# A change to a kernel

A Trainium2 kernel in raw Bass. Each change is traced through the code before it is run; then its result is given, and at the end why.

## The inputs

From the reference program:

~~~python
kernel_name = 'mk_flamingo_gated_d1_seqx_r4_0f1a32'
~~~

The reference program's inputs, by name, type and shape:

~~~text
x: float32 [2, 1024, 256]
ctx_1024: float32 [2, 77, 256]
g_xattn: float32 [1]
g_ffn: float32 [1]
L0_xattn_Wq: float32 [256, 256]
L0_xattn_bq: float32 [256]
L0_xattn_Wk: float32 [256, 256]
L0_xattn_bk: float32 [256]
L0_xattn_Wv: float32 [256, 256]
L0_xattn_bv: float32 [256]
L0_xattn_Wo: float32 [256, 256]
L0_xattn_bo: float32 [256]
L0_ffn_w_gate: float32 [704, 256]
L0_ffn_w_up: float32 [704, 256]
L0_ffn_w_down: float32 [256, 704]
~~~

## The kernel

This version passes the check below. Parts that the changes do not touch are left out, as marked.

~~~python
from contextlib import ExitStack
import numpy as np
import concourse.bass as bass
from concourse import mybir
F32 = mybir.dt.float32
F32R = mybir.dt.float32r
BF16 = mybir.dt.bfloat16
ALU = mybir.AluOpType
ACT = mybir.ActivationFunctionType
AX = mybir.AxisListType
P = 128
B, L, D = 2, 1024, 256
S = 77
NH, HD = 16, 16
I = 704
BLK = 16
KC = D // P
TILES = B * L // P
HPC = P // HD
GH = 4
# ... lines 21 to 28 stand in the diff
HC = (I + P - 1) // P
# ... lines 30 to 33 left out
XQ_AT = 7
# ... lines 35 to 51 stand in the diff
            return st.enter_context(nc.sbuf_tensor(name, shape, dt))
        def sem(name):
            return st.enter_context(nc.semaphore(name))
# ... lines 55 to 61 stand in the diff
        wo = sb("wo", [P, KC, D])
# ... lines 63 to 69 left out
        tg = sb("tg", [P, 2])
        mhalf = sb("mhalf", [P, 1])
        eps = sb("eps", [P, 1])
        below1 = sb("below1", [P, 1])
# ... lines 74 to 80 stand in the diff
        kTl = sb("kTl", [P, KC, B * S])
        kh = sb("kh", [P, B, KC, HPC * S], F32R)
        kl = sb("kl", [P, B, KC, HPC * S], F32R)
# ... lines 84 to 103 left out
        negmax = sb("negmax", [P, 2, NH])
# ... lines 105 to 111 stand in the diff
        ve2 = sb("ve2", [P, 2])
# ... lines 113 to 134 left out
        psG = [st.enter_context(nc.psum_tensor(f"psG{b}", [P, 512], F32)) for b in range(2)]
        psT = [st.enter_context(nc.psum_tensor(f"psT{b}", [P, 512], F32)) for b in range(2)]
        psO = [st.enter_context(nc.psum_tensor(f"psO{b}", [P, 512], F32)) for b in range(2)]
        X_PAIRS = [0, 1, 2, 4, TILES // 2]
        l_x = [sem(f"l_x{k}") for k in range(len(X_PAIRS) - 1)]
        l_first = sem("l_first")
        (l_ctx, l_ident, l_wk, l_wq, l_wv, l_wo, l_vmask, l_bk, l_gates, l_bq, l_kmask, l_bv, l_bo, l_gate, l_up,
         l_down) = [sem(n) for n in ("l_ctx", "l_ident", "l_wk", "l_wq", "l_wv", "l_wo", "l_vmask", "l_bk", "l_gates",
                                     "l_bq", "l_kmask", "l_bv", "l_bo", "l_gate", "l_up", "l_down")]
        (s_fill, s_const, s_rows, s_cT, s_cTs, s_kT, s_kTs, s_ksp, s_kl, s_v, s_vs, s_vr, s_vb, s_tg,
         s_gbo) = [sem(n) for n in ("s_fill", "s_const", "s_rows", "s_cT", "s_cTs", "s_kT", "s_kTs", "s_ksp",
                                    "s_kl", "s_v", "s_vs", "s_vr", "s_vb", "s_tg", "s_gbo")]
        s_kh = [sem(f"s_kh{b}") for b in range(B)]
        (w_max, w_scale, w_inv, w_a, w_c, w_t, w_r, w_q, w_T, w_hi, w_lo, w_dT, w_ds) = [
            sem(n) for n in ("w_max", "w_scale", "w_inv", "w_a", "w_c", "w_t", "w_r", "w_q", "w_T", "w_hi",
                             "w_lo", "w_dT", "w_ds")]
# ... lines 151 to 159 stand in the diff
        PARTS = [(j * JW, j * JW + w, range(j * JW // P, (j * JW + w + P - 1) // P)) for j, w in enumerate(JS)]
        z_step = [sem(f"z_step{k}") for k in range(len(PARTS))]
        z_c, z_q, z_hT, z_hTs = [sem(n) for n in ("z_c", "z_q", "z_hT", "z_hTs")]
        c_xT, c_hi, c_lo, c_gu, c_th, c_t1, c_h = [sem(n) for n in ("c_xT", "c_hi", "c_lo", "c_gu", "c_th", "c_t1", "c_h")]
        (d_max, d_scale, d_inv, d_hr, d_a, d_c, d_cb, d_t, d_r, d_q, d_hT, d_hTs, d_dn, d_out, d_st) = [
            sem(n) for n in ("d_max", "d_scale", "d_inv", "d_hr", "d_a", "d_c", "d_cb", "d_t", "d_r", "d_q", "d_hT", "d_hTs",
# ... lines 166 to 168 left out
        def done(eng, s, per, n, k=None):
            if not isinstance(n, int) or n >= 0:
                eng.wait_ge(s, per * n + (per if k is None else k))
# ... lines 172 to 174 left out
        def free(eng, *readers):
            for s, per, n, k in readers:
                if live(n):
                    return done(eng, s, per, n, k)
        def just(i, k):
            return isinstance(i, int) and i == k
# ... lines 181 to 253 left out
        def _(act):
# ... lines 255 to 280 left out
            def weights_hi(t):
                k, lo, hi = W_BANKS[t]
                act.wait_ge(w_T, t + 1)
                for r0, r1, to in w_parts(lo, hi):
                    ins = act.activation(wgh[:, k, to:to + r1 - r0], psG[t % 2][:, r0 - lo:r1 - lo], ACT.Copy)
                ins.then_inc(w_hi, 1)
            def weights_down(t):
                act.wait_ge(w_dT, t + 1)
                full = min(2, I // P - 2 * t)
                ins = act.activation(wdT[:, 2 * t:2 * t + full, :].rearrange("p c n -> p (c n)"),
                                     psG[t % 2][:, 0:full * D], ACT.Copy)
                if full < 2:
                    ins = act.activation(wdT[0:I % P, 2 * t + 1, :], psG[t % 2][0:I % P, D:2 * D], ACT.Copy)
                ins.then_inc(w_ds, 1)
            def exps(n, p, g):
# ... lines 296 to 305 stand in the diff
            def xn_out(n, p):
                done(act, q_xnT, 1, n)
                done(act, q_q, 1, n - 2)
                act.activation(xnT[:, p], psT[1][:, 0:KC * P], ACT.Copy).then_inc(q_xnTs, 1)
            def q_rounded(n, p):
                if just(n, 0):
# ... lines 312 to 314 left out
                for k in range(KC):
                    act.activation(qh[:, p, k], psO[0][:, k * P:(k + 1) * P], ACT.Identity,
                                   bias=bqc[:, k:k + 1]).then_inc(q_hi, 1)
            def probs_out(n, p, part):
                a, m = [(0, 4), (4, 4), (8, 2)][part]
                bank = psT[1] if part == 2 else psT[0]
                done(act, b_pT, 3, n, part + 1)
# ... lines 322 to 331 stand in the diff
                act.activation(xqh[:, p].rearrange("p k t -> p (k t)"), psT[0][:, 0:KC * P], ACT.Copy).then_inc(c_hi, 1)
# ... lines 333 to 359 left out
            def head():
# ... lines 361 to 375 left out
                weights_c(1)
# ... lines 377 to 386 stand in the diff
                exps(1, 1, 2)
# ... lines 388 to 390 left out
                weights_hi(3)
# ... lines 392 to 402 stand in the diff
                xn_out(4, 0)
                weights_hi(4)
                weights_hi(5)
# ... lines 406 to 415 stand in the diff
                weights_down(0)
# ... lines 417 to 422 stand in the diff
                weights_down(2)
# ... lines 424 to 430 stand in the diff
                x_magic(1)
# ... lines 432 to 434 left out
                q_rounded(6, 0)
# ... lines 436 to 447 stand in the diff
                tanh(1, 1, 2)
# ... lines 449 to 453 left out
                exps(6, 0, 1)
# ... lines 455 to 465 stand in the diff
                tanh(2, 0, 2)
                h_out(1, 1, 0)
                h_out(1, 1, 1)
            def iteration(i, par):
                pq, ps, pb, pc, pd = [(par + k) % 2 for k in (1, 0, 1, 0, 1)]
                x_magic(i - 2 - LAG)
                xn_out(i + 1, pq)
                probs_out(i - 1, pb, 1)
# ... lines 474 to 484 stand in the diff
                h_out(i - 3 - LAG, pd, 0)
# ... lines 486 to 488 left out
            def tail():
                xn_out(14, 0)
                x_magic(9)
# ... lines 492 to 504 stand in the diff
                h_out(8, 0, 1)
# ... lines 506 to 510 left out
                x_magic(11)
# ... lines 512 to 522 stand in the diff
# ... lines 523 to 527 left out
# ... lines 528 to 538 stand in the diff
# ... lines 539 to 544 left out
# ... lines 545 to 553 stand in the diff
# ... lines 554 to 586 left out
        def _(dve):
            dve.memset(ones[:, :], 1.0).then_inc(s_fill, 1)
            dve.memset(probs[:, :, NH * S:], 0.0).then_inc(s_fill, 1)
            dve.memset(hq[:, :, I:], 0.0).then_inc(s_fill, 1)
            dve.memset(wdT[I % P:, HC - 1, :], 0.0).then_inc(s_fill, 1)
            def context_out():
                dve.wait_ge(s_cT, 1)
                dve.tensor_copy(ctxT[:, :, :, :].rearrange("p k b s -> p (k b s)"),
                                psT[0][:, 0:KC * B * S]).then_inc(s_cTs, 1)
# ... lines 596 to 602 stand in the diff
                for k in range(KC):
                    dve.tensor_scalar(kT[:, k], psT[1][:, k * B * S:(k + 1) * B * S], bkc[:, k:k + 1], 0.25, ALU.add,
                                      ALU.mult).then_inc(s_kTs, 1)
# ... lines 606 to 611 left out
            def keys(b):
                dve.wait_ge(s_ksp, 1)
                dve.wait_ge(l_kmask, 16)
                for k in range(KC):
                    ins = dve.tensor_tensor(kh[:, b, k].rearrange("p (h s) -> p h s", s=S),
                                            kTh[:, k, b * S:(b + 1) * S].bitcast(F32).unsqueeze(1).to_broadcast([P, HPC, S]),
                                            kmask[:, :].unsqueeze(2).to_broadcast([P, HPC, S]), ALU.mult)
                ins.then_inc(s_kh[b], 1)
# ... lines 620 to 628 stand in the diff
# ... lines 629 to 634 left out
                dve.tensor_reduce(m, blocks(wraw[:, at:at + w]), AX.X, ALU.max,
# ... lines 636 to 755 left out
            def gate_bias():
                dve.wait_ge(s_tg, 1)
                dve.wait_ge(l_bo, 16)
                dve.tensor_scalar(gbo[:, :], bo_b[:, :], tg[:, 0:1], None, ALU.mult).then_inc(s_gbo, 1)
            def x_lo(n, p):
                done(dve, c_hi, 1, n)
# ... lines 762 to 775 stand in the diff
                dve.scalar_tensor_tensor(out=Xt(n), in0=psO[0][:, 0:D], scalar=tg[:, 0:1], in1=Xt(n), op0=ALU.mult,
                                         op1=ALU.add).then_inc(b_x1, 1)
            def x1_stats(n, p):
                done_apart(dve, b_x1, 1, n, 2 + p)
                dve.bn_stats(st2[:, p], Xt(n)).then_inc(b_st, 1)
            def x1_mean(n, p):
                done_apart(dve, b_st, 1, n, 4 + p)
                dve.bn_aggr(mv2[:, p], st2[:, p]).then_inc(b_mv, 1)
# ... lines 784 to 818 left out
            def head():
# ... lines 820 to 846 left out
# ... lines 847 to 852 stand in the diff
# ... lines 853 to 861 left out
# ... lines 862 to 867 stand in the diff
# ... lines 868 to 878 left out
# ... lines 879 to 884 stand in the diff
# ... lines 885 to 895 left out
# ... lines 896 to 901 stand in the diff
# ... lines 902 to 915 left out
# ... lines 916 to 921 stand in the diff
# ... lines 922 to 952 left out
# ... lines 953 to 958 stand in the diff
# ... lines 959 to 980 left out
# ... lines 981 to 986 stand in the diff
# ... lines 987 to 1002 left out
            def iteration(i, par):
                pq, ps, pb, pc, pd = [(par + k) % 2 for k in (1, 0, 1, 0, 1)]
# ... lines 1005 to 1010 stand in the diff
# ... lines 1011 to 1015 left out
                att_norm(i - 1, pb)
# ... lines 1017 to 1039 left out
            def tail():
# ... lines 1041 to 1044 left out
                x_sub(9)
                x_quant(9, 1)
                x1_stats(11, 1)
                norm_q_mean(15, 1)
                h_floor(8, 0)
                x1_mean(10, 0)
                x1_mean(11, 1)
                maxima(13, 1, 0)
# ... lines 1053 to 1067 left out
                maxima(13, 1, 3)
# ... lines 1069 to 1074 stand in the diff
                x1_mean(12, 0)
# ... lines 1076 to 1106 left out
                maxima(14, 0, 3)
# ... lines 1108 to 1113 stand in the diff
                h_max(10, 0, 2)
# ... lines 1115 to 1132 left out
                maxima(15, 1, 3)
# ... lines 1134 to 1139 stand in the diff
                gated(11, 1, 1)
# ... lines 1141 to 1240 left out
        def _(pool):
            pool.memset(mhalf[:, :], -0.5).then_inc(s_const, 1)
            pool.memset(eps[:, :], EPS).then_inc(s_const, 1)
            pool.memset(below1[:, :], BELOW_1).then_inc(s_const, 1)
            pool.wait_ge(s_const, 3)
            def rstd(s_in, s_ve, s_out, s_used, mv, ve, out_, n, p):
                done(pool, s_in, 1, n)
                pool.tensor_tensor(ve[:, p:p + 1], mv[:, p, 1:2], eps[:, :], ALU.add).then_inc(s_ve, 1)
                done(pool, s_ve, 1, n)
                done(pool, s_used, 1, n - 2)
                pool.tensor_tensor(out_[:, p:p + 1], ve[:, p:p + 1], mhalf[:, :], ALU.pow).then_inc(s_out, 1)
            def keys_lo(b):
                pool.wait_ge(s_ksp, 2)
                pool.wait_ge(l_kmask, 16)
                for k in range(KC):
                    ins = pool.tensor_tensor(kl[:, b, k].rearrange("p (h s) -> p h s", s=S),
                                             kTl[:, k, b * S:(b + 1) * S].unsqueeze(1).to_broadcast([P, HPC, S]),
                                             kmask[:, :].unsqueeze(2).to_broadcast([P, HPC, S]), ALU.mult)
                ins.then_inc(s_kl, 1)
            def weights_a(k):
                at, w, nb = wpiece(k)
# ... lines 1262 to 1266 left out
            def weights_q(k):
                at, w, nb = wpiece(k)
# ... lines 1269 to 1271 left out
            def h_quant(n, p):
# ... lines 1273 to 1276 left out
                pool.tensor_tensor(blocks(hq[:, p, 0:I]), blocks(ha[:, p]), per_block(hs[:, p], HB),
                                   ALU.mult).then_inc(d_q, 1)
            def h_ratio(n, p):
                done(pool, d_inv, 1, n)
                pool.tensor_tensor(hr[:, p], hr[:, p], below1[:, :].to_broadcast([P, HB]), ALU.mult).then_inc(d_hr, 1)
                done(pool, d_hr, 1, n)
                done(pool, d_q, 1, n - 2)
                pool.tensor_tensor(blocks(ha[:, p]), blocks(h[:, p]), per_block(hr[:, p], HB), ALU.mult).then_inc(d_a, 1)
            def add_bias(n):
                if just(n, 0):
                    pool.wait_ge(s_gbo, 1)
                done(pool, q_xn, 1, n)
                pool.tensor_tensor(Xt(n), Xt(n), gbo[:, :], ALU.add).then_inc(q_xg, 1)
            def head():
# ... lines 1291 to 1296 left out
                rstd(q_mv, q_ve, q_rstd, q_xn, mv1, ve1, rstd1, 3, 1)
                weights_a(1)
                weights_q(0)
                weights_a(2)
                add_bias(0)
                add_bias(1)
                add_bias(2)
                add_bias(3)
                weights_q(1)
                weights_q(2)
                weights_a(3)
                weights_a(4)
                rstd(q_mv, q_ve, q_rstd, q_xn, mv1, ve1, rstd1, 4, 0)
                rstd(q_mv, q_ve, q_rstd, q_xn, mv1, ve1, rstd1, 5, 1)
                weights_q(3)
                weights_q(4)
                rstd(b_mv, b_ve, b_rstd, b_xn, mv2, ve2, rstd2, 0, 0)
                rstd(b_mv, b_ve, b_rstd, b_xn, mv2, ve2, rstd2, 1, 1)
                rstd(q_mv, q_ve, q_rstd, q_xn, mv1, ve1, rstd1, 6, 0)
                rstd(q_mv, q_ve, q_rstd, q_xn, mv1, ve1, rstd1, 7, 1)
                rstd(b_mv, b_ve, b_rstd, b_xn, mv2, ve2, rstd2, 2, 0)
                rstd(q_mv, q_ve, q_rstd, q_xn, mv1, ve1, rstd1, 8, 0)
                add_bias(4)
                add_bias(5)
                h_ratio(0, 0)
                h_quant(0, 0)
                rstd(b_mv, b_ve, b_rstd, b_xn, mv2, ve2, rstd2, 3, 1)
                add_bias(6)
                add_bias(7)
                h_ratio(1, 1)
                h_quant(1, 1)
                h_ratio(2, 0)
            def iteration(i, par):
                pq, ps, pb, pc, pd = [(par + k) % 2 for k in (1, 0, 1, 0, 1)]
                add_bias(i + 1)
                rstd(q_mv, q_ve, q_rstd, q_xn, mv1, ve1, rstd1, i + 2, ps)
                h_quant(i - 3 - LAG, pd)
                rstd(b_mv, b_ve, b_rstd, b_xn, mv2, ve2, rstd2, i - 1 - LAG, pb)
                h_ratio(i - 2 - LAG, pc)
            def tail():
                add_bias(14)
                rstd(q_mv, q_ve, q_rstd, q_xn, mv1, ve1, rstd1, 15, 1)
                rstd(b_mv, b_ve, b_rstd, b_xn, mv2, ve2, rstd2, 10, 0)
                rstd(b_mv, b_ve, b_rstd, b_xn, mv2, ve2, rstd2, 11, 1)
                h_quant(8, 0)
                rstd(b_mv, b_ve, b_rstd, b_xn, mv2, ve2, rstd2, 12, 0)
                add_bias(15)
                h_ratio(9, 1)
                h_quant(9, 1)
                h_ratio(10, 0)
                rstd(b_mv, b_ve, b_rstd, b_xn, mv2, ve2, rstd2, 13, 1)
                h_quant(10, 0)
                h_ratio(11, 1)
                rstd(b_mv, b_ve, b_rstd, b_xn, mv2, ve2, rstd2, 14, 0)
                h_quant(11, 1)
                h_ratio(12, 0)
                rstd(b_mv, b_ve, b_rstd, b_xn, mv2, ve2, rstd2, 15, 1)
# ... lines 1354 to 1362 left out
        def _(pe):
            def context_T():
                pe.wait_ge(l_ctx, 16)
                pe.wait_ge(l_ident, 16)
                for k in range(KC):
                    for b in range(B):
                        at = (k * B + b) * S
                        ins = pe.transpose(psT[0][:, at:at + S], ctxs[:, b, k * P:(k + 1) * P], ident[0:S, 0:S])
                ins.then_inc(s_cT, 1)
            def keys_proj():
                pe.wait_ge(s_cTs, 1)
                pe.wait_ge(l_wk, 16)
                for m in range(KC):
                    for k in range(KC):
                        ins = pe.matmul(psT[1][:, m * B * S:(m + 1) * B * S], wk[:, k, m * P:(m + 1) * P],
                                        ctxT[:, k].rearrange("p b s -> p (b s)"), start=(k == 0), stop=(k == KC - 1))
                ins.then_inc(s_kT, 1)
            def values_in(b):
# ... lines 1381 to 1384 left out
                o = psO[1][0:S, b * D:(b + 1) * D]
                for k in range(KC):
                    pe.matmul(o, ctxT[:, k, b], wv[:, k, :], start=(k == 0), stop=False)
                pe.matmul(o, ones[:, 0:S], bvr[:, :], start=False, stop=True).then_inc(s_v, 1)
            def values_rows(b):
# ... lines 1390 to 1399 stand in the diff
                pe.wait_ge(w_q, lo // (4 * P) + 1)
                if t < B:
                    pe.wait_ge(s_vb, t + 1)
                if t >= 2:
                    pe.wait_ge(w_lo, t - 1)
                for r in range(lo, hi, P):
                    at = r // P * D + k * P
                    ins = pe.transpose(psG[t % 2][:, r - lo:r - lo + P], wraw[:, at:at + P], ident[:, :])
                ins.then_inc(w_T, 1)
            def weights_dT(t):
# ... lines 1410 to 1414 left out
                for c in range(2 * t, 2 * t + 2):
                    m = min(P, I - c * P)
                    for k in range(KC):
                        at = 2 * I * D // P + k * I + c * P
# ... lines 1419 to 1439 left out
            def gate_up(n, p, j):
# ... lines 1441 to 1448 left out
                at, w = 2 * JW * j, 2 * JS[j]
                o = psG[(p + j) % 2][:, 0:w]
                for k in range(KC):
                    pe.matmul(o, xqh[:, p, k], wgh[:, k, at:at + w], start=(k == 0), stop=False)
                    pe.matmul(o, xqh[:, p, k], wgl[:, k, at:at + w], start=False, stop=False)
                if j == 0:
                    done(pe, c_lo, 1, n)
                for k in range(KC):
# ... lines 1457 to 1468 stand in the diff
                return pe.matmul(psO[1][:, 0:D], hT[:, p, c * P:(c + 1) * P], wdT[:, c, :], start=(c == first),
                                 stop=(c == last))
            def turn(o, src, m):
                for k in range(m):
                    ins = pe.transpose(o[:, k * P:(k + 1) * P], src[:, k * P:(k + 1) * P], ident[:, :])
                return ins
            def xn_T(n, p):
# ... lines 1476 to 1482 stand in the diff
                    pe.wait_ge(l_wq, 16)
                done(pe, q_xnTs, 1, n)
                free(pe, (b_x1, 1, n - 3, 1), (q_lo, KC, n - 1, KC))
                for m in range(KC):
                    for k in range(KC):
                        ins = pe.matmul(psO[0][:, m * P:(m + 1) * P], wq[:, k, m * P:(m + 1) * P],
                                        xnT[:, p, k * P:(k + 1) * P], start=(k == 0), stop=(k == KC - 1))
                ins.then_inc(q_q, 1)
            def probs_T(n, p, part):
# ... lines 1492 to 1495 left out
                if part == 0:
                    free(pe, (c_lo, 1, n - 2 - LAG, 1), (b_pTs, 3, n - 1, 2))
                    turn(psT[0], probs[:, p], 4).then_inc(b_pT, 1)
                elif part == 1:
                    free(pe, (d_hTs, 2, n - 3 - LAG, 2), (b_pTs, 3, n, 1))
                    turn(psT[0], probs[:, p, 4 * P:8 * P], 4).then_inc(b_pT, 1)
                else:
                    free(pe, (q_xnTs, 1, n + 2, 1), (d_hTs, 2, n - 3 - LAG, 1))
                    turn(psT[1], probs[:, p, 8 * P:], 2).then_inc(b_pT, 1)
            def values_a(n, p):
                free(pe, (d_out, 1, n - 3 - LAG, 1), (b_at, 1, n - 1, 1))
# ... lines 1507 to 1520 stand in the diff
                                    stop=(k == KC - 1))
                ins.then_inc(b_wo, 1)
            def x_T(n, p):
                done(pe, b_q, 1, n)
                if just(n, LAST):
# ... lines 1526 to 1528 left out
                turn(psT[0], xq[:, p], KC).then_inc(c_xT, 1)
            def hidden_T(n, p, part):
                bank = hidden_banks(n)[part]
                done(pe, d_q, 1, n)
                if just(n, LAST - 2):
                    done(pe, s_ex, NG, LAST)
# ... lines 1535 to 1541 stand in the diff
                turn(bank, hq[:, p, a * P:(a + m) * P], m).then_inc(d_hT, 1)
            def down_all(n, p):
                free(pe, (b_at, 1, n + 2 + LAG, 1), (d_out, 1, n - 1, 1))
                for c in DOWN:
                    if c == DOWN[0]:
                        done(pe, d_hTs, 2, n, 1)
                    if c == 0:
                        done(pe, d_hTs, 2, n, 2)
                    ins = down(p, c, DOWN[0], DOWN[-1])
                ins.then_inc(d_dn, 1)
            def last_T(k, p):
# ... lines 1553 to 1559 stand in the diff
                chunks = PARTS[k][2]
                turn(Z_BANKS[k], hq[:, p, chunks[0] * P:], len(chunks)).then_inc(z_hT, 1)
            def last_down(k, p):
                if k == 0:
                    done(pe, d_out, 1, LAST - 1)
                pe.wait_ge(z_hTs, k + 1)
                for c in PARTS[k][2]:
                    ins = down(p, c, 0, HC - 1)
                if k == len(PARTS) - 1:
                    ins.then_inc(d_dn, 1)
            def head():
# ... lines 1571 to 1592 left out
# ... lines 1593 to 1600 stand in the diff
# ... lines 1601 to 1606 left out
# ... lines 1607 to 1617 stand in the diff
# ... lines 1618 to 1621 left out
# ... lines 1622 to 1630 stand in the diff
# ... lines 1631 to 1636 left out
# ... lines 1637 to 1648 stand in the diff
# ... lines 1649 to 1655 left out
# ... lines 1656 to 1666 stand in the diff
# ... lines 1667 to 1676 left out
# ... lines 1677 to 1685 stand in the diff
# ... lines 1686 to 1690 left out
            def iteration(i, par):
                pq, ps, pb, pc, pd = [(par + k) % 2 for k in (1, 0, 1, 0, 1)]
                xn_T(i + 1, pq)
                probs_T(i - 1, pb, 1)
                scores(i, ps, 0)
                scores(i, ps, 1)
# ... lines 1697 to 1707 stand in the diff
# ... lines 1708 to 1712 left out
            def tail():
# ... lines 1714 to 1717 left out
# ... lines 1718 to 1728 stand in the diff
# ... lines 1729 to 1739 left out
# ... lines 1740 to 1748 stand in the diff
# ... lines 1749 to 1757 left out
# ... lines 1758 to 1766 stand in the diff
# ... lines 1767 to 1771 left out
# ... lines 1772 to 1782 stand in the diff
# ... lines 1783 to 1829 left out
~~~

## The check

Each version is built for the chip and then run in the instruction-level simulator with its race detector on. The run must end, and the outputs must be finite and agree with the reference within bounds. A version can fail by a data race, a semaphore race, a deadlock, NaN or inf, wrong values, a read of memory that it has not written, or a refusal by the build. The simulator fills memory that was never written with NaN and refuses most reads of bytes that still belong to an earlier tile.

## Change 1, to the kernel above

~~~diff
--- before.py
+++ after.py
@@ -21,8 +21,10 @@
 NG = NH // GH
 GW = GH * S
 SC = (NH * S + P - 1) // P
-SLOTS = 3
-VW = HD + 1
+SLOTS = 4
+SHIFTS = 3
+ROWS_A = 8
+PAIRW = 2 * HD
 JW = 256
 JS = [min(JW, I - j * JW) for j in range((I + JW - 1) // JW)]
 NJ = len(JS)
@@ -35,17 +37,19 @@
 LAG = 2
 FIRST_LOOP, TRIPS = 7, 3
 def head_base(c):
-    return min(c * P // S, NH - SLOTS)
+    return min(c * P // S // 2 * 2, NH - SLOTS)
+def head_pairs(c):
+    return range(c * P // S // 2, min((c + 1) * P, NH * S) // S // 2 + 1) if c < SC - 1 else range(NH // 2 - 1, NH // 2)
 def constants():
     ident = np.eye(P, dtype=np.float32)
     row = np.arange(P)
     kmask = (row[:, None] // HD == np.arange(HPC)[None, :]).astype(np.float32)
-    vmask = np.zeros((P, SC, SLOTS, VW), np.float32)
+    vmask = np.zeros((P, SC, SLOTS, HD), np.float32)
     for c in range(SC):
         r = c * P + row
         for j in range(SLOTS):
             vmask[:, c, j, :] = ((r // S == head_base(c) + j) & (r < NH * S))[:, None]
-    return ident, kmask, vmask.reshape(P, SC * SLOTS * VW)
+    return ident, kmask, vmask.reshape(P, SC * SLOTS * HD)
 def build(nc, x, ctx, g_x, g_f, Wq, bq, Wk, bk, Wv, bv, Wo, bo, Wg, Wu, Wd, ident_c, kmask_c, vmask_c, out):
     with ExitStack() as st:
         def sb(name, shape, dt=F32):
@@ -55,7 +59,7 @@
         X = sb("X", [P, TILES * D])
         ident = sb("ident", [P, P])
         kmask = sb("kmask", [P, HPC])
-        vblk = sb("vblk", [P, B, SC, SLOTS * VW])
+        vblk = sb("vblk", [P, B, SC, SLOTS * HD])
         wq = sb("wq", [P, KC, D])
         wk = sb("wk", [P, KC, D])
         wv = sb("wv", [P, KC, D])
@@ -74,7 +78,7 @@
         scratch = sb("scratch", [P, 6])
         ctxs = sb("ctxs", [S, B, D])
         ctxT = sb("ctxT", [P, KC, B, S])
-        rows = sb("rows", [S, SLOTS * S])
+        rows = sb("rows", [S, SHIFTS * S])
         vs = sb("vs", [S, B, D])
         kT = sb("kT", [P, KC, B * S])
         kTh = sb("kTh", [P, KC, B * S], F32R)
@@ -105,7 +109,8 @@
         probs = sb("probs", [P, 2, SC * P])
         pT = sb("pT", [P, 2, SC * P])
         rsum = sb("rsum", [P, 2, NH])
-        att = sb("att", [P, 2, D])
+        rinv = sb("rinv", [P, 2, NH])
+        rinvT = sb("rinvT", [P, 2, KC * P])
         attT = sb("attT", [P, 2, KC * P])
         st2 = sb("st2", [P, 2, 6])
         mv2 = sb("mv2", [P, 2, 2])
@@ -151,9 +156,9 @@
         (q_st, q_mv, q_ve, q_rstd, q_xn, q_xg, q_xnT, q_xnTs, q_q, q_hi, q_lo) = [
             sem(n) for n in ("q_st", "q_mv", "q_ve", "q_rstd", "q_xn", "q_xg", "q_xnT", "q_xnTs", "q_q", "q_hi", "q_lo")]
         s_sc, s_mx, s_ex, s_px = sem("s_sc"), sem("s_mx"), sem("s_ex"), sem("s_px")
-        (b_pT, b_pTs, b_pv, b_rc, b_at, b_atT, b_atTs, b_wo, b_x1, b_st, b_mv, b_ve, b_rstd, b_xn, b_max,
+        (b_pT, b_pTs, b_pv, b_rc, b_at, b_rcT, b_rcTs, b_wo, b_x1, b_st, b_mv, b_ve, b_rstd, b_xn, b_max,
          b_scale, b_inv, b_a, b_c, b_t, b_r, b_q) = [
-            sem(n) for n in ("b_pT", "b_pTs", "b_pv", "b_rc", "b_at", "b_atT", "b_atTs", "b_wo", "b_x1",
+            sem(n) for n in ("b_pT", "b_pTs", "b_pv", "b_rc", "b_at", "b_rcT", "b_rcTs", "b_wo", "b_x1",
                              "b_st", "b_mv", "b_ve", "b_rstd", "b_xn", "b_max", "b_scale", "b_inv", "b_a", "b_c",
                              "b_t", "b_r", "b_q")]
         LAST = TILES - 1
@@ -296,10 +301,11 @@
                 done(act, s_mx, NG, n, g + 1)
                 if g == 0:
                     done(act, b_pT, 3, n - 2)
+                    done(act, b_rc, 1, n - 2)
                 for k in range(GH):
                     hd = g * GH + k
                     ins = act.activation(probs[:, p, hd * S:(hd + 1) * S], psS[g % 2][:, k * S:(k + 1) * S],
-                                         ACT.Exp, bias=negmax[:, p, hd:hd + 1])
+                                         ACT.Exp, bias=negmax[:, p, hd:hd + 1], accum_out=rsum[:, p, hd:hd + 1])
                     if hd == 8 * P // S:
                         ins.then_inc(s_px, 1)
                 ins.then_inc(s_ex, 1)
@@ -322,10 +328,10 @@
                 if part == 0:
                     done(act, b_pv, 1, n - 2)
                 act.activation(pT[:, p, a * P:(a + m) * P], bank[:, 0:m * P], ACT.Copy).then_inc(b_pTs, 1)
-            def att_out(n, p):
-                done(act, b_atT, 1, n)
-                done(act, b_wo, 1, n - 2)
-                act.activation(attT[:, p], psT[1][:, 0:KC * P], ACT.Copy).then_inc(b_atTs, 1)
+            def sum_out(n, p):
+                done(act, b_rcT, 1, n)
+                done(act, b_at, 1, n - 2)
+                act.activation(rinvT[:, p], psT[1][:, 0:KC * P], ACT.Copy).then_inc(b_rcTs, 1)
             def x_hi(n, p):
                 done(act, c_xT, 1, n)
                 done(act, c_gu, NJ, n - 2)
@@ -377,10 +383,10 @@
                 probs_out(0, 0, 1)
                 probs_out(0, 0, 2)
                 weights_c(2)
+                sum_out(0, 0)
                 q_rounded(2, 0)
                 exps(1, 1, 0)
                 exps(1, 1, 1)
-                att_out(0, 0)
                 weights_hi(0)
                 weights_hi(1)
                 probs_out(1, 1, 0)
@@ -392,11 +398,11 @@
                 probs_out(1, 1, 1)
                 probs_out(1, 1, 2)
                 exps(2, 0, 0)
+                sum_out(1, 1)
                 exps(2, 0, 1)
                 q_rounded(3, 1)
                 weights_c(3)
                 weights_c(4)
-                att_out(1, 1)
                 probs_out(2, 0, 0)
                 exps(2, 0, 2)
                 exps(2, 0, 3)
@@ -406,10 +412,10 @@
                 probs_out(2, 0, 1)
                 probs_out(2, 0, 2)
                 exps(3, 1, 0)
+                sum_out(2, 0)
                 exps(3, 1, 1)
                 q_rounded(4, 0)
                 probs_out(3, 1, 0)
-                att_out(2, 0)
                 exps(3, 1, 2)
                 exps(3, 1, 3)
                 xn_out(5, 1)
@@ -417,6 +423,7 @@
                 probs_out(3, 1, 1)
                 probs_out(3, 1, 2)
                 x_magic(0)
+                sum_out(3, 1)
                 exps(4, 0, 0)
                 exps(4, 0, 1)
                 weights_down(1)
@@ -424,7 +431,6 @@
                 x_hi(0, 0)
                 q_rounded(5, 1)
                 exps(4, 0, 2)
-                att_out(3, 1)
                 tanh(0, 0, 0)
                 tanh(0, 0, 1)
                 exps(4, 0, 3)
@@ -436,12 +442,12 @@
                 probs_out(4, 0, 1)
                 probs_out(4, 0, 2)
                 exps(5, 1, 0)
+                sum_out(4, 0)
                 exps(5, 1, 1)
                 x_hi(1, 1)
                 h_magic(0, 0)
                 exps(5, 1, 2)
                 tanh(1, 1, 0)
-                att_out(4, 0)
                 probs_out(5, 1, 0)
                 exps(5, 1, 3)
                 tanh(1, 1, 1)
@@ -455,11 +461,11 @@
                 probs_out(5, 1, 1)
                 probs_out(5, 1, 2)
                 h_magic(1, 1)
+                sum_out(5, 1)
                 exps(6, 0, 2)
                 exps(6, 0, 3)
                 x_hi(2, 0)
                 tanh(2, 0, 0)
-                att_out(5, 1)
                 q_rounded(7, 1)
                 probs_out(6, 0, 0)
                 tanh(2, 0, 1)
@@ -474,11 +480,11 @@
                 probs_out(i - 1, pb, 2)
                 exps(i, ps, 0)
                 q_rounded(i + 1, pq)
+                sum_out(i - 1, pb)
                 h_magic(i - 3 - LAG, pd)
                 x_hi(i - 2 - LAG, pc)
                 exps(i, ps, 1)
                 tanh(i - 2 - LAG, pc, 0)
-                att_out(i - 1, pb)
                 exps(i, ps, 2)
                 tanh(i - 2 - LAG, pc, 1)
                 probs_out(i, ps, 0)
@@ -492,13 +498,13 @@
                 probs_out(12, 0, 1)
                 probs_out(12, 0, 2)
                 h_magic(8, 0)
+                sum_out(12, 0)
                 x_hi(9, 1)
                 q_rounded(14, 0)
                 exps(13, 1, 0)
                 exps(13, 1, 1)
                 tanh(9, 1, 0)
                 tanh(9, 1, 1)
-                att_out(12, 0)
                 probs_out(13, 1, 0)
                 x_magic(10)
                 h_out(8, 0, 0)
@@ -512,11 +518,11 @@
                 x_hi(10, 0)
                 probs_out(13, 1, 2)
                 h_magic(9, 1)
+                sum_out(13, 1)
                 exps(14, 0, 0)
                 exps(14, 0, 1)
                 tanh(10, 0, 0)
                 q_rounded(15, 1)
-                att_out(13, 1)
                 probs_out(14, 0, 0)
                 x_magic(12)
                 tanh(10, 0, 1)
@@ -528,11 +534,11 @@
                 probs_out(14, 0, 1)
                 probs_out(14, 0, 2)
                 h_magic(10, 0)
+                sum_out(14, 0)
                 x_hi(11, 1)
                 exps(15, 1, 0)
                 exps(15, 1, 1)
                 tanh(11, 1, 0)
-                att_out(14, 0)
                 probs_out(15, 1, 0)
                 exps(15, 1, 2)
                 exps(15, 1, 3)
@@ -545,9 +551,9 @@
                 h_magic(11, 1)
                 probs_out(15, 1, 2)
                 x_hi(12, 0)
+                sum_out(15, 1)
                 tanh(12, 0, 0)
                 tanh(12, 0, 1)
-                att_out(15, 1)
                 tanh(12, 0, 2)
                 h_out(11, 1, 0)
                 h_out(11, 1, 1)
@@ -596,7 +602,7 @@
             def rows_fill():
                 dve.wait_ge(l_ident, 16)
                 dve.tensor_copy(rows[:, :].rearrange("p (j s) -> p j s", s=S),
-                                ident[0:S, 0:S].unsqueeze(1).to_broadcast([S, SLOTS, S])).then_inc(s_rows, 1)
+                                ident[0:S, 0:S].unsqueeze(1).to_broadcast([S, SHIFTS, S])).then_inc(s_rows, 1)
             def keys_bias():
                 dve.wait_ge(s_kT, 1)
                 dve.wait_ge(l_bk, 16)
@@ -620,9 +626,10 @@
             def values_mask(b):
                 dve.wait_ge(s_vr, b + 1)
                 dve.wait_ge(l_vmask, 32)
-                v4 = vblk[:, b].rearrange("p c (h v) -> p c h v", v=VW)[:, :, :, 0:HD]
-                dve.tensor_tensor(v4, psG[b][:, 0:SC * SLOTS * HD].rearrange("p (c h v) -> p c h v", h=SLOTS, v=HD),
-                                  v4, ALU.mult).then_inc(s_vb, 1)
+                w = SLOTS * HD
+                va, vz = [vblk[:, b, c0:c1].rearrange("p c v -> p (c v)") for c0, c1 in ((0, ROWS_A), (ROWS_A, SC))]
+                dve.tensor_tensor(va, psG[b][:, 0:ROWS_A * w], va, ALU.mult)
+                dve.tensor_tensor(vz, psO[1][:, b * 2 * w:(b + 1) * 2 * w], vz, ALU.mult).then_inc(s_vb, 1)
             def weights_scale(k):
                 at, w, nb = wpiece(k)
                 if k == 0:
@@ -762,14 +769,15 @@
                 dve.tensor_tensor(xql[:, p].rearrange("p k t -> p (k t)"), psT[0][:, 0:KC * P],
                                   xqh[:, p].rearrange("p k t -> p (k t)").bitcast(F32),
                                   ALU.subtract).then_inc(c_lo, 1)
+            def sum_inv(n, p):
+                done(dve, s_ex, NG, n)
+                done(dve, b_rcT, 1, n - 2)
+                dve.reciprocal(rinv[:, p], rsum[:, p]).then_inc(b_rc, 1)
             def att_norm(n, p):
-                o = psO[1][:, 0:NH * VW].rearrange("p (h v) -> p h v", v=VW)
                 done(dve, b_pv, 1, n)
-                dve.reciprocal(rsum[:, p], o[:, :, HD]).then_inc(b_rc, 1)
-                done(dve, b_rc, 1, n)
-                done(dve, b_atT, 1, n - 2)
-                dve.tensor_tensor(att[:, p].rearrange("p (h v) -> p h v", v=HD), o[:, :, 0:HD],
-                                  rsum[:, p].unsqueeze(2).to_broadcast([P, NH, HD]), ALU.mult).then_inc(b_at, 1)
+                done(dve, b_rcTs, 1, n)
+                done(dve, b_wo, 1, n - 2)
+                dve.tensor_tensor(attT[:, p], psO[1][:, 0:KC * P], rinvT[:, p], ALU.mult).then_inc(b_at, 1)
             def x1_sum(n, p):
                 done(dve, b_wo, 1, n)
                 done(dve, q_xg, 1, n)
@@ -847,6 +855,7 @@
                 q_rest(1, 1)
                 weights_scale(2)
                 values_mask(0)
+                sum_inv(0, 0)
                 values_mask(1)
                 maxima(1, 1, 0)
                 maxima(1, 1, 1)
@@ -862,6 +871,7 @@
                 norm_q_stats(4, 0)
                 weights_lo(0)
                 weights_lo(1)
+                sum_inv(1, 1)
                 norm_q_mean(4, 0)
                 weights_scale(3)
                 norm_q_stats(5, 1)
@@ -879,6 +889,7 @@
                 q_rest(3, 1)
                 weights_add(3)
                 weights_add(4)
+                sum_inv(2, 0)
                 x1_sum(1, 1)
                 maxima(3, 1, 0)
                 weights_sub(3)
@@ -896,6 +907,7 @@
                 x1_norm(0, 0)
                 norm_q_stats(6, 0)
                 x_max(0)
+                sum_inv(3, 1)
                 x_scale(0)
                 x_inv(0)
                 x1_stats(1, 1)
@@ -916,6 +928,7 @@
                 x_max(1)
                 x_lo(0, 0)
                 norm_q_apply(6, 0)
+                sum_inv(4, 0)
                 x_scale(1)
                 norm_q_mean(7, 1)
                 x_inv(1)
@@ -953,6 +966,7 @@
                 h_floor(0, 0)
                 x1_mean(3, 1)
                 h_add(0, 0)
+                sum_inv(5, 1)
                 gated(1, 1, 0)
                 hidden(1, 1, 0)
                 h_max(1, 1, 0)
@@ -981,6 +995,7 @@
                 x_quant(2, 0)
                 x_scale(3)
                 h_floor(1, 1)
+                sum_inv(6, 0)
                 h_add(1, 1)
                 att_norm(5, 1)
                 x_lo(2, 0)
@@ -1005,6 +1020,7 @@
                 residual_out(i - 4 - LAG)
                 maxima(i, ps, 0)
                 maxima(i, ps, 1)
+                sum_inv(i - 1, pb)
                 x_add(i - 2 - LAG)
                 norm_q_stats(i + 2, ps)
                 x_sub(i - 2 - LAG)
@@ -1069,6 +1085,7 @@
                 x1_sum(12, 0)
                 x1_stats(12, 0)
                 x_add(10)
+                sum_inv(13, 1)
                 x_sub(10)
                 x_max(11)
                 h_max(9, 1, 0)
@@ -1108,6 +1125,7 @@
                 gated(10, 0, 1)
                 gated(10, 0, 2)
                 hidden(10, 0, 1)
+                sum_inv(14, 0)
                 hidden(10, 0, 2)
                 h_max(10, 0, 0)
                 h_max(10, 0, 1)
@@ -1134,6 +1152,7 @@
                 x_sub(12)
                 x_quant(12, 0)
                 x_scale(13)
+                sum_inv(15, 1)
                 x_inv(13)
                 x_a(13)
                 h_max(11, 1, 0)
@@ -1390,10 +1409,11 @@
                 if b == 0:
                     pe.wait_ge(s_rows, 1)
                     pe.wait_ge(s_vs, B)
+                w = SLOTS * HD
                 for c in range(SC):
                     hb, r = head_base(c) * HD, c * P % S
-                    ins = pe.matmul(psG[b][:, c * SLOTS * HD:(c + 1) * SLOTS * HD], rows[:, r:r + P],
-                                    vs[:, b, hb:hb + SLOTS * HD], start=True, stop=True)
+                    o = psG[b][:, c * w:(c + 1) * w] if c < ROWS_A else psO[1][:, (2 * b + c - ROWS_A) * w:(2 * b + c - ROWS_A + 1) * w]
+                    ins = pe.matmul(o, rows[:, r:r + P], vs[:, b, hb:hb + w], start=True, stop=True)
                 ins.then_inc(s_vr, 1)
             def weights_T(t):
                 k, lo, hi = W_BANKS[t]
@@ -1457,12 +1477,17 @@
                     ins = pe.matmul(o, xql[:, p, k], wgh[:, k, at:at + w], start=False, stop=(k == KC - 1))
                 ins.then_inc(c_gu, 1)
             def values(n, p, c0, c1):
+                if just(n, 0) and c0 == 0:
+                    pe.wait_ge(s_vb, B)
                 for c in range(c0, c1):
                     if c % 4 == 0:
                         done(pe, b_pTs, 3, n, c // 4 + 1)
-                    at = head_base(c) * VW
-                    ins = pe.matmul(psO[1][:, at:at + SLOTS * VW], pT[:, p, c * P:(c + 1) * P], vblk[:, p, c, :],
-                                    start=(c == 0), stop=(c == SC - 1), skip_group_check=True)
+                    for t in head_pairs(c):
+                        j, at = t % 4, (2 * t - head_base(c)) * HD
+                        ins = pe.matmul(psO[1][j * PAIRW:(j + 1) * PAIRW, t // 4 * P:(t // 4 + 1) * P],
+                                        vblk[:, p, c, at:at + PAIRW], pT[:, p, c * P:(c + 1) * P],
+                                        start=(t // 4 == 0 and c == 2 * t * S // P), stop=(c == min((2 * t + 2) * S - 1, NH * S - 1) // P),
+                                        skip_group_check=True)
                 return ins
             DOWN = [*range(4, HC), *range(4)]
             def down(p, c, first, last):
@@ -1476,7 +1501,7 @@
                 done(pe, q_xn, 1, n)
                 if just(n, 0):
                     pe.wait_ge(s_kTs, KC)
-                free(pe, (d_hTs, 2, n - 5 - LAG, 1), (b_atTs, 1, n - 3, 1), (q_xnTs, 1, n - 1, 1))
+                free(pe, (d_hTs, 2, n - 5 - LAG, 1), (b_rcTs, 1, n - 3, 1), (q_xnTs, 1, n - 1, 1))
                 turn(psT[1], xn[:, p], KC).then_inc(q_xnT, 1)
             def q_proj(n, p):
                 if just(n, 0):
@@ -1507,14 +1532,17 @@
                 values(n, p, 0, XQ_AT)
             def values_b(n, p):
                 values(n, p, XQ_AT, SC).then_inc(b_pv, 1)
-            def att_T(n, p):
-                done(pe, b_at, 1, n)
+            def sums_T(n, p):
+                done(pe, b_rc, 1, n)
                 free(pe, (b_pTs, 3, n, 3))
-                turn(psT[1], att[:, p], KC).then_inc(b_atT, 1)
+                for k in range(KC):
+                    each = rinv[:, p, k * HPC:(k + 1) * HPC].unsqueeze(2).to_broadcast([P, HPC, HD])
+                    ins = pe.transpose(psT[1][:, k * P:(k + 1) * P], each, ident[:, :])
+                ins.then_inc(b_rcT, 1)
             def attention_out(n, p):
                 if just(n, 0):
                     pe.wait_ge(l_wo, 16)
-                done(pe, b_atTs, 1, n)
+                done(pe, b_at, 1, n)
                 free(pe, (q_lo, KC, n + 2, KC), (b_x1, 1, n - 1, 1))
                 for k in range(KC):
                     ins = pe.matmul(psO[0][:, 0:D], attT[:, p, k * P:(k + 1) * P], wo[:, k, :], start=(k == 0),
@@ -1535,7 +1563,7 @@
                 elif just(n, LAST - 1):
                     done(pe, d_hTs, 2, n - 1, part + 1)
                 elif part == 0:
-                    free(pe, (b_atTs, 1, n + 2 + LAG, 1), (d_hTs, 2, n - 1, 1))
+                    free(pe, (b_rcTs, 1, n + 2 + LAG, 1), (d_hTs, 2, n - 1, 1))
                 else:
                     free(pe, (b_pTs, 3, n + 3 + LAG, 1), (c_lo, 1, n + 1, 1), (d_hTs, 2, n - 1, 2))
                 a, m = [(4, 2), (0, 4)][part]
@@ -1553,7 +1581,7 @@
                 if k == 0:
                     done(pe, c_lo, 1, LAST)
                 elif k == 1:
-                    done(pe, b_atTs, 1, LAST)
+                    done(pe, b_rcTs, 1, LAST)
                 else:
                     done(pe, d_hTs, 2, LAST - 1, 1)
                 pe.wait_ge(z_q, k + 1)
@@ -1593,8 +1621,8 @@
                 weights_T(1)
                 values_a(0, 0)
                 values_b(0, 0)
+                sums_T(0, 0)
                 scores(1, 1, 2)
-                att_T(0, 0)
                 scores(1, 1, 3)
                 xn_T(3, 1)
                 probs_T(1, 1, 0)
@@ -1607,11 +1635,11 @@
                 probs_T(1, 1, 2)
                 values_a(1, 1)
                 values_b(1, 1)
+                sums_T(1, 1)
                 q_proj(3, 1)
                 probs_T(2, 0, 0)
                 scores(2, 0, 2)
                 scores(2, 0, 3)
-                att_T(1, 1)
                 xn_T(4, 0)
                 weights_T(4)
                 weights_T(5)
@@ -1622,9 +1650,9 @@
                 probs_T(2, 0, 2)
                 values_a(2, 0)
                 values_b(2, 0)
+                sums_T(2, 0)
                 scores(3, 1, 2)
                 q_proj(4, 0)
-                att_T(2, 0)
                 probs_T(3, 1, 0)
                 scores(3, 1, 3)
                 weights_dT(0)
@@ -1637,12 +1665,12 @@
                 scores(4, 0, 1)
                 values_a(3, 1)
                 values_b(3, 1)
+                sums_T(3, 1)
                 weights_dT(2)
                 scores(4, 0, 2)
                 scores(4, 0, 3)
                 x_T(0, 0)
                 q_proj(5, 1)
-                att_T(3, 1)
                 gate_up(0, 0, 0)
                 gate_up(0, 0, 1)
                 scores(5, 1, 0)
@@ -1656,11 +1684,11 @@
                 probs_T(4, 0, 2)
                 values_a(4, 0)
                 values_b(4, 0)
+                sums_T(4, 0)
                 x_T(1, 1)
                 scores(5, 1, 2)
                 scores(5, 1, 3)
                 gate_up(1, 1, 0)
-                att_T(4, 0)
                 probs_T(5, 1, 0)
                 gate_up(1, 1, 1)
                 gate_up(1, 1, 2)
@@ -1677,9 +1705,9 @@
                 scores(6, 0, 3)
                 values_a(5, 1)
                 values_b(5, 1)
+                sums_T(5, 1)
                 x_T(2, 0)
                 q_proj(7, 1)
-                att_T(5, 1)
                 gate_up(2, 0, 0)
                 probs_T(6, 0, 0)
                 gate_up(2, 0, 1)
@@ -1697,11 +1725,11 @@
                 probs_T(i - 1, pb, 2)
                 q_proj(i + 1, pq)
                 values_a(i - 1, pb)
+                values_b(i - 1, pb)
+                sums_T(i - 1, pb)
                 x_T(i - 2 - LAG, pc)
-                values_b(i - 1, pb)
                 scores(i, ps, 2)
                 gate_up(i - 2 - LAG, pc, 0)
-                att_T(i - 1, pb)
                 gate_up(i - 2 - LAG, pc, 1)
                 attention_out(i - 1, pb)
                 scores(i, ps, 3)
@@ -1718,11 +1746,11 @@
                 probs_T(12, 0, 2)
                 values_a(12, 0)
                 values_b(12, 0)
+                sums_T(12, 0)
                 x_T(9, 1)
                 q_proj(14, 0)
                 gate_up(9, 1, 0)
                 gate_up(9, 1, 1)
-                att_T(12, 0)
                 scores(13, 1, 2)
                 scores(13, 1, 3)
                 probs_T(13, 1, 0)
@@ -1740,9 +1768,9 @@
                 scores(14, 0, 1)
                 values_a(13, 1)
                 values_b(13, 1)
+                sums_T(13, 1)
                 gate_up(10, 0, 0)
                 probs_T(14, 0, 0)
-                att_T(13, 1)
                 gate_up(10, 0, 1)
                 gate_up(10, 0, 2)
                 scores(14, 0, 2)
@@ -1758,9 +1786,9 @@
                 x_T(11, 1)
                 values_a(14, 0)
                 values_b(14, 0)
+                sums_T(14, 0)
                 gate_up(11, 1, 0)
                 probs_T(15, 1, 0)
-                att_T(14, 0)
                 scores(15, 1, 2)
                 scores(15, 1, 3)
                 gate_up(11, 1, 1)
@@ -1772,11 +1800,11 @@
                 probs_T(15, 1, 1)
                 probs_T(15, 1, 2)
                 values_a(15, 1)
+                values_b(15, 1)
+                sums_T(15, 1)
                 x_T(12, 0)
-                values_b(15, 1)
                 gate_up(12, 0, 0)
                 gate_up(12, 0, 1)
-                att_T(15, 1)
                 gate_up(12, 0, 2)
                 hidden_T(11, 1, 0)
                 hidden_T(11, 1, 1)
~~~

### Trace

1. Hunks, in order.
 - Constants: `SLOTS` 3→4, new `SHIFTS = 3`, `ROWS_A = 8`, `PAIRW = 32`; even `head_base`, new `head_pairs`; vmask and `vblk` lose the ones column.
 - Buffers: `rows` uses SHIFTS; `att` goes; `rinv`, `rinvT` arrive.
 - Semaphores: `b_atT/b_atTs` become `b_rcT/b_rcTs`.
 - ACT: `exps` gains `accum_out=rsum` and a `b_rc` wait; `att_out` becomes `sum_out`, with moved calls.
 - DVE: `values_mask` reads psG[b] and psO[1]; `sum_inv` is new, with calls in head, iteration and tail; `att_norm` writes attT.
 - PE: `values_rows` spills to psO[1]; `values` writes transposed pairs by quadrant; `att_T` becomes `sums_T` on psT[1]; call order moves.

2. Chunk geometry. SC = 10, S = 77. `head_pairs` gives c0 {0}, c1 {0,1}, c2 {1,2}, c3 {2,3}, c4 {3,4}, c5 {4}, c6 {4,5}, c7 {5,6}, c8 {6,7}, c9 {7}. Pair t covers rows 154t to 154t+153: pair 0 in chunks 0-1, pair 4 (616-769) in 4-6, pair 7 (1078-1231) in 8-9. All match. `head_base` is 0,0,2,4,6,8,8,10,12,12, so `at` is 0 or 32 and `at+PAIRW` ≤ 64. In bounds.

3. Does `start` clear a live sum? Starts fall at t=0,c=0; t=1,c=1; t=2,c=2; t=3,c=3, one per quadrant j. Pair 4 (quadrant 0, columns 128:256) first writes at c=4 with bits clear and overwrites. The Trainium skill's PSUM page puts the clear at bank × written quadrants, so quadrant 0's start does not touch quadrant 1. Stops: pair 0 at 153//128 = 1, pair 4 at 769//128 = 6, pair 7 at 9. Right. Output partition 32j with 32 columns is a legal column tile.

4. Layout. Pair t lands at partitions 32(t%4), column block t//4, which is feature 32t of the old attT. `sums_T` repeats each rinv head 16 times, so row h*16+v of block k is head 8k+h. `att_norm` multiplies matching elements, with one PSUM input and one SBUF input. Whether the builder takes the three-dimensional broadcast `each` as a transpose input is not settled by printed lines; the later operand dims are only element steps along a partition.

5. `values_rows`: r < 77, so r+128 ≤ 204 < 231. `hb + w` ≤ 192+64 = 256. psG gets 8*64 = 512 columns; psO[1] gets 0:128 for b=0 and 128:256 for b=1. Its old contents (`values_in`) are consumed, by `pe.wait_ge(s_vs, B)`. Can DVE `values_mask(0)` read psO[1] while PE runs `values_rows(1)` into the same bank? `s_vr >= 1` allows it unless DVE's preceding `q_rest(1, 1)` depends on PE work after both row calls. PE lines 1571-1592 are left out, so this stays open. The later reuse by `values` is closed by `pe.wait_ge(s_vb, B)`.

6. psT[1] in steady state, i=8: `xn_T(9)` waits `d_hTs` for 2, part 1; `probs_T(7,..,2)` waits `q_xnTs` for 9; `sums_T(7)` waits `b_pTs` for 7, part 3. The hidden transpose of tile 3 waits `b_rcTs` for 7. The bank is handed over correctly. rinvT: `sum_out(n)` waits `b_at` n-2. attT: `att_norm(n)` waits `b_wo` n-2, and `attention_out` waits `b_at`. rsum: `exps(n)` waits `b_rc` n-2. All close provided that b_rc counts tiles exactly.

7. Does b_rc count tiles? FIRST_LOOP = 7 and TRIPS = 3. Pool's head ends its first-norm rstd at 8, iteration does `i + 2`, tail does 15: the loop covers 9..14, so i = 7..12. ACT agrees: `sum_out` 0..5 in head, i-1 = 6..11 in the loop, 12..15 in the tail. PE `sums_T` has the same split.
 DVE `sum_inv`: head calls (0),(1),(2),(3),(4),(5) and also `sum_inv(6, 0)` between `h_floor(1, 1)` and `h_add(1, 1)`. The loop has `sum_inv(i - 1, pb)`, tiles 6..11. The tail has (13),(14),(15). So tile 6 is done twice and tile 12 never.

8. Could an unseen `sum_inv(12, 0)` exist? Hunk offsets: -1005/+1020 is offset 15, one line is added, and the next hunk, -1069/+1085, is offset 16. No added line lies between, and the left-out tail lines predate the function. Likewise -981/+995 is 14 and grows to 15 by the head call. Both facts stand.

9. Values of b_rc. After the head: 7. Iteration i=7 runs `sum_inv(6)` again: b_rc = 8. Iteration i=8 runs `sum_inv(7)`: 9. After i=12: 13.

10. First consequence, i=7. PE `sums_T(6)` has `done(pe, b_rc, 1, n)`, needing b_rc ≥ 7, already met by the head. It reads rinv[:, 0]. DVE's repeated `dve.reciprocal(rinv[:, p], rsum[:, p])` has p = 0, and waits only `s_ex` for tile 6 and `done(dve, b_rcT, 1, n - 2)`, that is b_rcT ≥ 5, met by `sums_T(4)`. Does anything else order the two? PE before its read passes `scores(7,..)`, `probs_T(6,2)`, `q_proj(8)` and `values(6)`; their printed waits concern copies, q_lo, b_x1, b_pTs, d_out and b_at of earlier tiles. DVE's write follows `maxima(7,..,1)`, which needs scores only, and PE issues those before `sums_T(6)`. Neither side waits on the other: the PE read and DVE write of rinv[:, 0] are unordered. The rewritten value is the same, yet the access pair is a race.

11. Second consequence, i=8. `sums_T(7)` needs b_rc ≥ 8, supplied by the duplicate. The real write of rinv[:, 1] is the increment to 9. PE's read is therefore not ordered after its own producer; the same happens for tiles 8..11.

12. Third consequence, tail. `sums_T(12)` needs 13, met after `sum_inv(11)`. rinv[:, 0] then holds tile 10's reciprocals, so tile 12 would be normalised by another tile's sums: finite and wrong, on every schedule. From `sum_inv(13)` on the count is exact again (14, 15, 16).

13. Does a deadlock come earlier? In i=7, `sum_inv` needs exps(6), finished in the head, and b_rcT 5. PE needs b_rc 7. The surplus only loosens waits. In the tail, `sum_inv(14)` follows `maxima(14, 0, 3)` and `gated(10, 0, 2)`, both fed by PE work before `sums_T(14)`. `sum_inv(15)` follows `maxima(15, 1, 3)`. No cycle in printed lines.

14. Weighing. The misplaced tile-6 call leaves rinv accesses unordered from the first loop trip, before tile 12's certain wrong values reach an output. b_rc has a single incrementing engine in order, so the fault lies in memory accesses and not in the counter. Step 5's bank question points at the same class. The broadcast transpose remains a lesser risk of refusal. The forecast is that the race detector stops the run over rinv.

Verdict before the run: it fails with a data race (chance of passing: 3 in 100).

### Result

The version was refused by the build.

~~~text
AssertionError: matmul: the stationary operand (lhsT) lowers to [[32, 128], [1, 8], [0, 16]], which must be a [K, M] pattern with exactly one free dimension (got 3 dims including the partition dim); slice or rearrange lhsT so its free dims merge (the compiler back end: "RHS AP can only have one free dimension")
  line 1381, in build: @block.tensor
  line 1840, in _: head()
  line 1624, in head: sums_T(0, 0)
  line 1540, in sums_T: ins = pe.transpose(psT[1][:, k * P:(k + 1) * P], each, ident[:, :])
~~~

## Trying a fix

Step 4 left open whether `each` is a legal input. In `sums_T(0, 0)`, reached from `head()`, `each` repeats 8 heads 16 times: [[32, 128], [1, 8], [0, 16]]. Steps 1 and 0 cannot merge, so the stationary operand has two free dimensions where one is allowed. The changed `pe.transpose` line set this off; its other inputs are plain slices. The repeats have to lie in SBUF before the transpose. `sum_inv` can write them, since a Vector input may be broadcast, and `turn` then reads contiguous blocks of 128. Steps 7, 8 and 12 also hold: tile 6 is inverted twice and tile 12 never. The head's `sum_inv(6, 0)` goes, and `sum_inv(12, 0)` enters the tail after `x_sub(9)`, which likely already waits for Scalar work later than tile 12's exps.

~~~diff
--- before.py
+++ after.py
@@ -110,5 +110,5 @@
         pT = sb("pT", [P, 2, SC * P])
         rsum = sb("rsum", [P, 2, NH])
-        rinv = sb("rinv", [P, 2, NH])
+        rinv = sb("rinv", [P, 2, D])
         rinvT = sb("rinvT", [P, 2, KC * P])
         attT = sb("attT", [P, 2, KC * P])
@@ -773,5 +773,6 @@
                 done(dve, s_ex, NG, n)
                 done(dve, b_rcT, 1, n - 2)
-                dve.reciprocal(rinv[:, p], rsum[:, p]).then_inc(b_rc, 1)
+                dve.reciprocal(rinv[:, p].rearrange("p (h v) -> p h v", v=HD),
+                               rsum[:, p].unsqueeze(2).to_broadcast([P, NH, HD])).then_inc(b_rc, 1)
             def att_norm(n, p):
                 done(dve, b_pv, 1, n)
@@ -996,5 +997,4 @@
                 x_scale(3)
                 h_floor(1, 1)
-                sum_inv(6, 0)
                 h_add(1, 1)
                 att_norm(5, 1)
@@ -1066,4 +1066,5 @@
                 x1_mean(10, 0)
                 x1_mean(11, 1)
+                sum_inv(12, 0)
                 maxima(13, 1, 0)
                 h_add(8, 0)
@@ -1536,8 +1537,5 @@
                 done(pe, b_rc, 1, n)
                 free(pe, (b_pTs, 3, n, 3))
-                for k in range(KC):
-                    each = rinv[:, p, k * HPC:(k + 1) * HPC].unsqueeze(2).to_broadcast([P, HPC, HD])
-                    ins = pe.transpose(psT[1][:, k * P:(k + 1) * P], each, ident[:, :])
-                ins.then_inc(b_rcT, 1)
+                turn(psT[1], rinv[:, p], KC).then_inc(b_rcT, 1)
             def attention_out(n, p):
                 if just(n, 0):
~~~

Each transpose now reads 128 contiguous values, and `b_rc` counts every tile once, with tile 12's reciprocals written before `sums_T(12, 0)` may read them. `rinv` grows from 32 to 512 elements per partition, 1920 bytes more, whose fit rests on unseen buffers. The bank shared by `values_mask(0)` and `values_rows(1)`, and the new quadrant writes in `values`, have never run. These risks leave the odds a little better than even. Chance of passing: 58 in 100.

The patched version failed with a data race.

~~~text
PsumBankConflict: PSUM bank conflict (core 0): DVE READ(psO1) and the earlier PE WRITE(psO1) both use PSUM bank 7, partitions 0-31, and nothing orders them: the earlier instruction is PE instruction #62 and engine DVE is only synchronized with PE instructions through #48. Two engines may not access one 2048-byte PSUM bank within the same 32-partition quadrant at the same time, reads included and whether or not their bytes overlap (here partitions 0-127 on PE and 0-127 on DVE): the bank is one single-ported RAM per partition and the hardware does not arbitrate. On trn2 the NEFF runs to completion and NRT reports TRAINIUM_NC_ERROR_TYPE_PSUM_COLLISION (NRT_EXEC_COMPLETED_WITH_ERR, code 1004), a colliding read can return corrupted data and a colliding Activation or DVE write is mostly dropped; measured for every pairing of a PE write, an Activation read or write and a DVE read or write in one block, clean across quadrants and across banks. Order the two with a semaphore wait, or put them on different banks. (neuron-cc's scheduler fences such pairs, in a pass concourse does not run; Tile 
~~~

### A second try, on top of the first

The build refusal is gone; a race that it hid now shows, the one step 5 left open. In the head, `values_rows(0)` and `values_rows(1)` both send chunks 8 and 9 to `psO[1]`, at columns 0:128 and 128:256. `values_mask(0)` waits `s_vr` for 1, and its second `tensor_tensor` reads `psO[1]`. Likely PE #48 ends `scores(0, 0, 3)`, and PE #62, DVE's unordered neighbour, is a write of b=1. Disjoint columns do not help, as the Trainium skill's PSUM page says: a bank and quadrant admit one engine. Before the change the two used psG[0] and psG[1]. The mask has to wait for both row calls, so `s_vr` at `B`. No second spare bank is printed, and a PE wait on `s_vb` would make the rows of b=1 wait for DVE.

~~~diff
--- before.py
+++ after.py
@@ -625,5 +625,5 @@
                 ins.then_inc(s_kh[b], 1)
             def values_mask(b):
-                dve.wait_ge(s_vr, b + 1)
+                dve.wait_ge(s_vr, B)
                 dve.wait_ge(l_vmask, 32)
                 w = SLOTS * HD
~~~

`s_vr` reaches 2 only after the last row matmul, so neither mask can meet a row write, and `values` still waits `s_vb` for 2. The run had issued PE #62 before the first mask had raised `s_vb`, so the rows of b=1 do not depend on that mask and no deadlock should follow. Steps 3 and 6 support the later `psO[1]` and `psT[1]` use, but none of it has run, and unseen tail lines remain. Chance of passing: 66 in 100.

The patched version passed the check.

The run confirms the three mends together; neither it nor the first try tested the `sum_inv` moves alone, and the patched version was not run on a chip. It cures the fault. What goes is the overlap of `values_mask(0)` with `values_rows(1)`. Its first `tensor_tensor` reads psG[0] and did not need that wait, which could stand before the second. Which calls PE #48 and #62 are was guessed from left-out lines.

## Why change 1 failed

The deciding rule comes from the build's message: a stationary operand has exactly one free dimension. Before the change, `att_T` passed `att` through `turn`, in plain slices. Behind the refusal stood a second rule, the Trainium skill's on PSUM: two engines may not access one bank and quadrant at once, whatever the columns. Separate banks had kept each mask clear of the other batch's row matmuls.

On a chip. The build refuses this version, so no program exists and nothing reaches a chip.

The trace in hindsight. Step 4 reached the deciding operand and left it open. Its remark that later dims are element steps along a partition did not address the stationary side. The pattern could be written down from the shape of `rinv`, `unsqueeze(2)` and `to_broadcast`.

Step 14 then called this a lesser risk and ranked a run-time race above it, although a build refusal comes first.

Step 5 asked the right question about psO[1], and the first try's run answered it with a race. The left-out lines were no reason to leave it unmended: nothing printed orders the two, and a wait for both row calls costs one line.

The count in steps 7 and 8 agrees with the code: tile 6 twice, tile 12 never. No run showed it as a failure, because the first try mended it before anything was simulated. In the patched version each tile is inverted once.

To carry over. When a change hands a broadcast or rearranged view to a transpose or matmul as the stationary operand, write out its [step, count] pairs and check that the free dimensions merge into one. Settle this before ranking any race or value fault, because the build meets it first. When a change moves outputs of two calls into one PSUM bank and they share a quadrant, order a reader on another engine against both calls: the reader may wait for both, or the later call may wait for the reader.
